# A change to a kernel

A Trainium2 kernel in Tile for eight cores. Each change is traced through the code before it is run; then its result is given, and at the end why.

## The inputs

From the reference program:

~~~python
kernel_name = 'mk_decoder_postln_d1_seqx_r4_5ae26f'
~~~

The reference program's inputs, by name, type and shape, before any split over the cores:

~~~text
x: bfloat16 [16, 112, 256]
ctx_768: bfloat16 [16, 375, 192]
L0_attn_Wq: bfloat16 [256, 256]
L0_attn_Wk: bfloat16 [256, 64]
L0_attn_Wv: bfloat16 [256, 64]
L0_attn_Wo: bfloat16 [256, 256]
L0_xattn_Wq: bfloat16 [256, 1024]
L0_xattn_Wk: bfloat16 [192, 1024]
L0_xattn_Wv: bfloat16 [192, 1024]
L0_xattn_Wout: bfloat16 [1024, 256]
L0_xattn_bout: bfloat16 [256]
L0_ffn_W1: bfloat16 [1024, 256]
L0_ffn_b1: bfloat16 [1024]
L0_ffn_W2: bfloat16 [256, 1024]
L0_ffn_b2: bfloat16 [256]
~~~

## The kernel

This version passes the check below.

~~~python
import concourse.bass as bass
from concourse import mybir
FP = mybir.dt.float32
BF = mybir.dt.bfloat16
AF = mybir.ActivationFunctionType
ALU = mybir.AluOpType
ENG = mybir.EngineType
ALL8 = ("core_a", "core_b", "hbm")
NKEY = 6000
NKT = 47
XSCALE = 1.5 / (128 ** 0.5)
CHUNKS = [3, 3, 3, 3, 2]
QT0 = [0, 3, 6, 9, 12]
UNITS = [([0, 1], 96, 0), ([2, 3], 96, 96), ([4], 32, 192)]
def input_shard_spec():
    return {
        "x": (ALL8, None, None),
        "ctx_768": (ALL8, None, None),
        "L0_xattn_Wq": (None, ALL8),
        "L0_xattn_Wk": (None, ALL8),
        "L0_xattn_Wv": (None, ALL8),
    }
def kernel(tc, ins, outs):
    nc = tc.nc
    with (
        tc.sbuf_pool(name="const", bufs=1) as cp,
        tc.sbuf_pool(name="pp", bufs=3) as pp,
        tc.sbuf_pool(name="small", bufs=2) as sm,
        tc.psum_pool(name="ps", bufs=3) as ps,
        tc.psum_pool(name="om", bufs=1) as pom,
    ):
        def const(name, shape, dt=BF):
            return cp.tile(shape, dt, name=name)
        CA = const("CA", [128, 2, 8, 375])
        CB = const("CB", [128, 8, 375])
        XG = [const(f"XG{b}", [128, 8, 2, 112]) for b in range(2)]
        OG = [const(f"OG{u}", [128, 8, t]) for u, (_, t, _) in enumerate(UNITS)]
        FG = [const(f"FG{u}", [t, 8, 256]) for u, (_, t, _) in enumerate(UNITS)]
        shared = [CA, CB, *XG, *OG, *FG]
        with tc.collective(
            replica_groups=[list(range(8))], shared_outs=[t[:] for t in shared], sems=14
        ) as cc:
            sems = list(cc.sems)
            def gather(dst, src):
                s = sems.pop(0)
                inc = cc.remote_dma_broadcast_einops(dst, src, remote_sem=s, repeat="R p f -> S p R f")
                cc.wait_inc(s, inc, acquire=[dst])
            def a2a(dst, src):
                s = sems.pop(0)
                inc = cc.remote_dma_broadcast_einops(dst, src, remote_sem=s, rearrange="R p (S f) -> S p R f")
                cc.wait_inc(s, inc, acquire=[dst])
            with tc.manual_schedule(engines={ENG.PE, ENG.DVE, ENG.Activation, ENG.Pool}):
                _body(tc, nc, ins, outs[0], const, pp, sm, ps, pom, CA, CB, XG, OG, FG, gather, a2a)
def _body(tc, nc, ins, out, const, pp, sm, ps, pom, CA, CB, XG, OG, FG, gather, a2a):
    mm = nc.tensor.matmul
    cl = const("cl", [125, 6, 192])
    ctx_v = ins["ctx_768"].rearrange("b s c -> (b s) c").rearrange("(p i) c -> p i c", i=6)
    nc.scalar.dma_start(out=cl[:], in_=ctx_v)
    xs = const("xs", [112, 2, 256])
    nc.sync.dma_start(out=xs[:], in_=ins["x"].rearrange("b t e -> t b e"))
    wq = const("wq", [128, 2, 256])
    nc.sync.dma_start(out=wq[:], in_=ins["L0_attn_Wq"].rearrange("(k p) n -> p k n", p=128))
    wk = const("wk", [128, 2, 64])
    nc.sync.dma_start(out=wk[:], in_=ins["L0_attn_Wk"].rearrange("(k p) n -> p k n", p=128))
    wv = const("wv", [128, 2, 64])
    nc.sync.dma_start(out=wv[:], in_=ins["L0_attn_Wv"].rearrange("(k p) n -> p k n", p=128))
    ident = const("ident", [128, 128])
    nc.gpsimd.memset(ident[:], 0.0)
    nc.gpsimd.affine_select(
        out=ident[:], in_=ident[:], compare_op=ALU.not_equal, fill=1.0, base=0,
        pattern=[[-1, 128]], channel_multiplier=1,
    )
    wkx = const("wkx", [128, 3, 128])
    wvx = const("wvx", [128, 4, 128])
    for t, n in ((wkx, "L0_xattn_Wk"), (wvx, "L0_xattn_Wv")):
        nc.gpsimd.memset(t[64:128, 1, :], 0.0)
        nc.gpsimd.memset(t[0:64, 2, :], 0.0)
        nc.sync.dma_start(out=t[:, 0, :], in_=ins[n][0:128, :])
        nc.sync.dma_start(out=t[0:64, 1, :], in_=ins[n][128:192, :])
        nc.sync.dma_start(out=t[64:128, 2, :], in_=ins[n][128:192, :])
    nc.gpsimd.tensor_copy(wvx[0:64, 3, :], wvx[0:64, 1, :])
    nc.gpsimd.tensor_copy(wvx[64:128, 3, :], wvx[64:128, 2, :])
    wo = const("wo", [128, 2, 256])
    nc.sync.dma_start(out=wo[:], in_=ins["L0_attn_Wo"].rearrange("(k p) n -> p k n", p=128))
    wqx = const("wqx", [128, 2, 128])
    nc.sync.dma_start(out=wqx[:], in_=ins["L0_xattn_Wq"].rearrange("(k p) n -> p k n", p=128))
    w1 = const("w1", [128, 8, 256])
    nc.sync.dma_start(out=w1[:], in_=ins["L0_ffn_W1"].rearrange("(k p) n -> p k n", p=128))
    w2 = const("w2", [128, 2, 1024])
    nc.sync.dma_start(out=w2[:], in_=ins["L0_ffn_W2"].rearrange("(k p) n -> p k n", p=128))
    wout = const("wout", [128, 8, 256])
    nc.sync.dma_start(out=wout[:], in_=ins["L0_xattn_Wout"].rearrange("(h p) n -> p h n", p=128))
    warm = const("warm", [1, 2], FP)
    nc.vector.memset(warm[:], 0.0)
    nc.scalar.activation(warm[:], warm[:], AF.Exp)
    wkp = const("wkp", [128, 2, 4, 32])
    nc.vector.memset(wkp[:], 0.0)
    wqp = const("wqp", [128, 2, 4, 4, 32])
    nc.vector.memset(wqp[:], 0.0)
    CBf = CB[:].rearrange("p r k -> p (r k)")
    CAf = CA[:].rearrange("p x r k -> p (x r k)")
    neghalf = const("neghalf", [128, 1], FP)
    nc.gpsimd.memset(neghalf[:], -0.5)
    va = const("va", [112, 2, 4, 17])
    nc.gpsimd.memset(va[:, :, :, 16:17], 1.0)
    V = const("V", [128, NKT, 129])
    nc.gpsimd.memset(V[:, :, 128:129], 1.0)
    ones_sq = const("ones_sq", [128, 128], FP)
    nc.gpsimd.memset(ones_sq[:], 1.0)
    b1p = const("b1p", [128, 128])
    b2p = const("b2p", [128, 256])
    bop = const("bop", [128, 256])
    for t in (b1p, b2p, bop):
        nc.gpsimd.memset(t[:], 0.0)
    nc.sync.dma_start(out=b1p[0:8, :], in_=ins["L0_ffn_b1"].rearrange("(f p) -> f p", p=128))
    nc.sync.dma_start(out=b2p[0:1, :], in_=ins["L0_ffn_b2"][:].unsqueeze(0))
    nc.sync.dma_start(out=bop[0:1, :], in_=ins["L0_xattn_bout"][:].unsqueeze(0))
    sel = const("sel", [128, 8, 96])
    e0 = const("e0", [128, 96])
    OM = [pom.tile([128, 512], FP, name=f"om{i}") for i in range(2)]
    mcur = [OM[1], OM[0]]
    def mbank(dt=FP):
        return mcur[0][:] if dt == FP else mcur[0][:].bitcast(dt)
    def obank(dt=FP):
        return mcur[1][:] if dt == FP else mcur[1][:].bitcast(dt)
    def ln_a(src, t):
        st = sm.tile([128, 6], FP, name="st")
        nc.vector.bn_stats(st[:t], src)
        mv = sm.tile([128, 2], FP, name="mv")
        nc.vector.bn_aggr(mv[:t], st[:t])
        ve = sm.tile([128, 1], FP, name="ve")
        nc.vector.tensor_scalar(ve[:t], mv[:t, 1:2], 1e-5, None, op0=ALU.add)
        rs = sm.tile([128, 1], FP, name="rs")
        nc.gpsimd.tensor_tensor(rs[:t], ve[:t], neghalf[:t], op=ALU.pow)
        return mv, rs
    def ln_b(src, t, dst, mvrs):
        mv, rs = mvrs
        nc.vector.tensor_scalar(dst, src, mv[:t, 0:1], rs[:t], op0=ALU.subtract, op1=ALU.mult)
    def ln(src, t, dst):
        ln_b(src, t, dst, ln_a(src, t))
    la = [const(f"la{p}", [128, 3, 125]) for p in range(2)]
    lb = const("lb", [128, 3, 125])
    clf = cl[:].rearrange("p i c -> p (i c)")
    for p in range(2):
        ct = ps.tile([128, 2, 1024], BF, name="s")
        for i in range(3):
            nc.tensor.transpose(ct[:, 0, i * 126 : i * 126 + 125], cl[:, 3 * p + i, 0:128], ident[:125, :125])
        for i in range(3):
            c0 = (3 * p + i) * 192 + (128 if p == 0 else 64)
            nc.tensor.transpose(ct[:, 1, i * 126 : i * 126 + 125], clf[:, c0 : c0 + 128], ident[:125, :125])
        r = slice(64 * p, 64 * p + 64)
        nc.vector.tensor_copy(la[p][:], ct[:, 0, 0:378].rearrange("p (i k) -> p i k", k=126)[:, :, 0:125])
        nc.scalar.copy(lb[r], ct[r, 1, 0:378].rearrange("p (i k) -> p i k", k=126)[:, :, 0:125])
        gather(CA[:, p], la[p][:].rearrange("p i k -> p (i k)"))
    gather(CB[:], lb[:].rearrange("p i k -> p (i k)"))
    for e in range(2):
        nc.vector.tensor_copy(wqp[:, e, :, :, 0:16], wq[:, e, :].rearrange("p (g j d) -> p j g d", g=4, j=4))
    nc.vector.tensor_copy(wkp[:, :, :, 0:16], wk[:].rearrange("p e (g d) -> p e g d", g=4))
    xT = const("xT", [128, 2, 224])
    xt = mbank(BF)[:, 0:448].rearrange("p (e t) -> p e t", e=2)
    for b in range(2):
        for e in range(2):
            nc.tensor.transpose(xt[:, e, b * 112 : b * 112 + 112], xs[:, b, e * 128 : e * 128 + 128], ident[:112, :112])
    nc.vector.tensor_copy(xT[:], xt)
    kv = obank()
    for e in range(2):
        mm(kv[:, 0:224], lhsT=wkp[:, e].rearrange("p g d -> p (g d)"), rhs=xT[:, e, :], start=e == 0, stop=e == 1)
    qs = ps.tile([128, 2, 512], FP, name="s")
    for j in range(4):
        for e in range(2):
            mm(qs[:, j // 2, (j % 2) * 224 : (j % 2) * 224 + 224],
               lhsT=wqp[:, e, j].rearrange("p g d -> p (g d)"), rhs=xT[:, e, :], start=e == 0, stop=e == 1)
    for b in range(2):
        for e in range(2):
            mm(kv[:112, 224 + 64 * b : 288 + 64 * b], lhsT=xT[:, e, b * 112 : b * 112 + 112], rhs=wv[:, e, :],
               start=e == 0, stop=e == 1)
    kT = const("kT", [128, 224])
    nc.scalar.copy(kT[:], kv[:, 0:224])
    qT = const("qT", [128, 4, 224])
    nc.vector.tensor_copy(qT[:, 0:2, :], qs[:, 0, 0:448].rearrange("p (j t) -> p j t", j=2))
    nc.scalar.copy(qT[:, 2:4, :], qs[:, 1, 0:448].rearrange("p (j t) -> p j t", j=2))
    nc.vector.tensor_copy(va[:, :, :, 0:16], kv[:112, 224:352].rearrange("p (b g d) -> p b g d", b=2, g=4))
    x1T = const("x1T", [128, 2, 2, 112])
    PT = []
    def self_s(b):
        P = pp.tile([112, 4, 4, 112], BF, name="PT")
        for gp in range(2):
            s = ps.tile([112, 2, 512], FP, name="s")
            for gi in range(2):
                g = 2 * gp + gi
                mm(s[:, gi, 0:448], lhsT=kT[32 * g : 32 * g + 16, b * 112 : b * 112 + 112],
                   rhs=qT[32 * g : 32 * g + 16, :, b * 112 : b * 112 + 112], start=True, stop=True)
            nc.scalar.activation(P[:, 2 * gp : 2 * gp + 2], s[:, :, 0:448].rearrange("p g (j t) -> p g j t", j=4),
                                 AF.Exp, scale=0.25)
        PT.append(P)
    AVT = []
    def self_av(b):
        if not AVT:
            AVT.append(ps.tile([112, 2, 512], FP, name="s"))
        o = AVT[0][:, b, 0:272].rearrange("p (h d) -> p h d", h=16)
        for h in range(16):
            mm(o[:, h, :], lhsT=PT[b][:, h // 4, h % 4, :], rhs=va[:, b, h // 4, :], start=True, stop=True)
        rec = sm.tile([112, 16], FP, name="rec")
        nc.vector.reciprocal(rec[:], o[:, :, 16])
        on = sm.tile([112, 16, 16], BF, name="on")
        nc.vector.tensor_tensor(on[:], o[:, :, 0:16], rec[:].unsqueeze(2).to_broadcast([112, 16, 16]), op=ALU.mult)
        return on
    def self_o(b, on):
        ot = mbank(BF)[:, 0:224].rearrange("p (e t) -> p e t", e=2)
        for e in range(2):
            nc.tensor.transpose(ot[:, e, :], on[:].rearrange("p h d -> p (h d)")[:, e * 128 : e * 128 + 128], ident[:112, :112])
        oT = sm.tile([128, 2, 112], BF, name="oT")
        nc.vector.tensor_copy(oT[:], ot)
        return oT
    def self_y(b, oT):
        y = obank()[:112, 256 * b : 256 * b + 256]
        for e in range(2):
            mm(y[:, e * 128 : e * 128 + 128], lhsT=xT[:, e, b * 112 : b * 112 + 112], rhs=ident[:], start=e == 0,
               stop=False, skip_group_check=True)
        for e in range(2):
            mm(y, lhsT=oT[:, e, :], rhs=wo[:, e, :], start=False, stop=e == 1, skip_group_check=True)
        return y
    def self_n(y, st):
        x1 = sm.tile([112, 256], BF, name="x1")
        ln_b(y, 112, x1[:], st)
        return x1
    def self_t(b, x1):
        t = mbank(BF)[:, 0:224].rearrange("p (e t) -> p e t", e=2)
        for e in range(2):
            nc.tensor.transpose(t[:, e, :], x1[:, e * 128 : e * 128 + 128], ident[:112, :112])
        nc.vector.tensor_copy(x1T[:, b], t)
        gather(XG[b][:].rearrange("p R e t -> p R (e t)"), x1T[:, b].rearrange("p e t -> p (e t)"))
    w1T = const("w1T", [128, 2, 1024])
    w2T = const("w2T", [128, 8, 256])
    KT = const("KT", [128, NKEY])
    ev = [0]
    def evac(dst, src):
        ev[0] += 1
        if ev[0] > 5 and ev[0] % 2:
            nc.vector.tensor_copy(dst, src)
        else:
            nc.scalar.copy(dst, src)
    def k_proj(g):
        s = ps.tile([128, 2, 512], FP, name="s")
        for i in range(2):
            c0 = (2 * g + i) * 500
            h = c0 // 3000
            mm(s[:, i, 0:500], lhsT=wkx[:, 0, :], rhs=CAf[:, c0 : c0 + 500], start=True, stop=False)
            mm(s[:, i, 0:500], lhsT=wkx[:, 1 + h, :], rhs=CBf[:, c0 - 3000 * h : c0 - 3000 * h + 500], start=False, stop=True)
        evac(KT[:, g * 1000 : g * 1000 + 1000].rearrange("p (i k) -> p i k", i=2), s[:, :, 0:500])
    def v_proj(g):
        s = ps.tile([128, 2, 4, 128], FP, name="s")
        kts = list(range(8 * g, min(8 * g + 8, NKT)))
        for i, kt in enumerate(kts):
            c0 = kt * 128
            n = min(128, NKEY - c0)
            d = s[:, i // 4, i % 4, :]
            mm(d[:n], lhsT=CAf[:, c0 : c0 + n], rhs=wvx[:, 0, :], start=True, stop=False)
            if c0 < 3000 < c0 + n:
                z = const("cbmix", [128, n])
                nc.gpsimd.memset(z[:], 0.0)
                nc.gpsimd.tensor_copy(z[0:64, 0 : 3000 - c0], CBf[0:64, c0:3000])
                nc.gpsimd.tensor_copy(z[64:128, 3000 - c0 : n], CBf[64:128, 0 : c0 + n - 3000])
                mm(d[:n], lhsT=z[:], rhs=wvx[:, 3, :], start=False, stop=True)
            else:
                h = c0 // 3000
                mm(d[:n], lhsT=CBf[:, c0 - 3000 * h : c0 - 3000 * h + n], rhs=wvx[:, 1 + h, :], start=False, stop=True)
        nf = len([kt for kt in kts if kt < NKT - 1])
        src = s[:].rearrange("p a b d -> p (a b) d")
        evac(V[:, 8 * g : 8 * g + nf, 0:128], src[:, 0:nf, :])
        if nf < len(kts):
            nc.vector.tensor_copy(V[:112, NKT - 1, 0:128], src[:112, nf, :])
    self_s(0)
    self_s(1)
    on0 = self_av(0)
    k_proj(0)
    oT0 = self_o(0, on0)
    on1 = self_av(1)
    y0 = self_y(0, oT0)
    st0 = ln_a(y0, 112)
    k_proj(1)
    oT1 = self_o(1, on1)
    v_proj(0)
    y1 = self_y(1, oT1)
    x10 = self_n(y0, st0)
    st1 = ln_a(y1, 112)
    v_proj(1)
    self_t(0, x10)
    x11 = self_n(y1, st1)
    k_proj(2)
    self_t(1, x11)
    v_proj(2)
    QT = const("QT", [128, 14, 8, 16])
    def q_proj(b, rg, tile):
        for e in range(2):
            mm(tile, lhsT=wqx[:, e, :], rhs=XG[b][:, rg * 4 : rg * 4 + 4, e, :], start=e == 0, stop=e == 1)
        src = tile.rearrange("p (r j t) -> p r j t", r=4, j=7)
        for r in range(4):
            nc.vector.tensor_copy(QT[:, b * 7 : b * 7 + 7, rg * 4 + r, :], src[:, r])
    for g in range(3, 6):
        k_proj(g)
        v_proj(g)
        if g == 3:
            s = ps.tile([128, 2, 512], FP, name="s")
            for rg in range(2):
                q_proj(0, rg, s[:, rg, 0:448])
    wabs = const("wabs", [128, 2], FP)
    def w_thr(i):
        w = (w1, w2)[i][:].rearrange("p a b -> p (a b)")
        nc.vector.tensor_reduce(wabs[:, i : i + 1], w, axis=mybir.AxisListType.X, op=ALU.add, apply_absolute_value=True)
    def w_consts():
        nc.vector.tensor_copy(sel[:], ident[:, 0:8].unsqueeze(2).to_broadcast([128, 8, 96]))
        nc.vector.tensor_copy(e0[:], ident[:, 0:1].to_broadcast([128, 96]))
    wt = [const(f"wt{i}", [128, 2048]) for i in range(2)]
    w1t = wt[0][:].rearrange("p (k f) -> p k f", k=2)
    w2t = wt[1][:].rearrange("p (f d) -> p f d", f=8)
    def w_tern():
        tot = mbank()[:, 0:2]
        mm(tot, lhsT=ones_sq[:], rhs=wabs[:], start=True, stop=True)
        thr = const("thr", [128, 2], FP)
        nc.vector.tensor_scalar(thr[:], tot, 1.0 / 262144.0, 1e-8, op0=ALU.mult, op1=ALU.max)
        tp = const("tp", [128, 2], FP)
        nc.vector.tensor_scalar(tp[:], thr[:], 0.5, None, op0=ALU.mult)
        tn = const("tn", [128, 2], FP)
        nc.vector.tensor_scalar(tn[:], thr[:], -0.5, None, op0=ALU.mult)
        for i, w in enumerate((w1T, w2T)):
            wf = w[:].rearrange("p a b -> p (a b)")
            a = const(f"wa{i}", [128, 2048])
            nc.vector.tensor_scalar(a[:], wf, tp[:, i : i + 1], -1.0, op0=ALU.is_gt, op1=ALU.add)
            nc.vector.scalar_tensor_tensor(wt[i][:], wf, tn[:, i : i + 1], a[:], op0=ALU.is_ge, op1=ALU.add)
    X1U, X2, X2T, HT, PRE = {}, {}, {}, {}, {}
    def u_gather(u):
        chs, t, t0 = UNITS[u]
        lh = const(f"x1u{u}", [128, 2, t])
        o = 0
        a = t0
        while a < t0 + t:
            b = a // 112
            z = min(t0 + t, (b + 1) * 112)
            nc.gpsimd.tensor_copy(lh[:, :, o : o + z - a], x1T[:, b, :, a - b * 112 : z - b * 112])
            o += z - a
            a = z
        X1U[u] = lh
    def wout_pre(u, m):
        chs, t, t0 = UNITS[u]
        mm(m[:t], lhsT=e0[:, :t], rhs=bop[:], start=True, stop=False, skip_group_check=True)
        for e in range(2):
            mm(m[:t, e * 128 : e * 128 + 128], lhsT=X1U[u][:, e, :], rhs=ident[:], start=False, stop=False,
               skip_group_check=True)
    def wout_main(u, m):
        chs, t, t0 = UNITS[u]
        for h in range(8):
            mm(m[:t], lhsT=OG[u][:, h, :], rhs=wout[:, h, :], start=False, stop=h == 7, skip_group_check=True)
        x2 = sm.tile([128, 256], BF, name="x2")
        ln(m[:t], t, x2[:t])
        X2[u] = x2
    def u_wout(u):
        m = mbank()[:, 0:256]
        wout_pre(u, m)
        wout_main(u, m)
    def u_x2t(u):
        chs, t, t0 = UNITS[u]
        mt = mbank(BF)[:, 0:256].rearrange("p (e t) -> p e t", e=2)
        for e in range(2):
            nc.tensor.transpose(mt[:, e, :t], X2[u][:t, e * 128 : e * 128 + 128], ident[:t, :t])
        X2T[u] = const(f"x2T{u}", [128, 2, t])
        nc.vector.tensor_copy(X2T[u][:], mt[:, :, :t])
    def ffn1_pre(u, f0, nf, hp):
        t = UNITS[u][1]
        mm(hp, lhsT=b1p[:], rhs=sel[:, f0 : f0 + nf, 0:t], start=True, stop=False, skip_group_check=True)
    def ffn1_main(u, f0, nf, hp):
        t = UNITS[u][1]
        for i in range(nf):
            f = f0 + i
            for e in range(2):
                mm(hp[:, i * t : i * t + t], lhsT=w1t[:, e, f * 128 : f * 128 + 128], rhs=X2T[u][:, e, :], start=False,
                   stop=i == nf - 1 and e == 1, skip_group_check=True)
    def u_ffn1(u, f0, nf):
        t = UNITS[u][1]
        if u not in PRE:
            PRE[u] = const(f"pre{u}", [128, 8, t], FP)
        hp = mbank()[:, 0 : nf * t]
        ffn1_pre(u, f0, nf, hp)
        ffn1_main(u, f0, nf, hp)
        nc.vector.tensor_copy(PRE[u][:, f0 : f0 + nf, :], hp.rearrange("p (f t) -> p f t", f=nf))
    def ffn2_pre(u, m):
        t = UNITS[u][1]
        mm(m[:t], lhsT=e0[:, :t], rhs=b2p[:], start=True, stop=False, skip_group_check=True)
        for e in range(2):
            mm(m[:t, e * 128 : e * 128 + 128], lhsT=X2T[u][:, e, :], rhs=ident[:], start=False, stop=False,
               skip_group_check=True)
    def ffn2_main(u, m):
        chs, t, t0 = UNITS[u]
        for f in range(8):
            mm(m[:t], lhsT=HT[u][:, f, :], rhs=w2t[:, f, :], start=False, stop=f == 7, skip_group_check=True)
        y = const(f"y3{u}", [t, 256])
        ln(m[:t], t, y[:])
        gather(FG[u][:], y[:])
        nc.sync.dma_start(out=out.rearrange("(R b) t e -> (b t) R e", b=2)[t0 : t0 + t], in_=FG[u][:])
    steps = []
    for c, n in enumerate(CHUNKS):
        for k in range(0, NKT, 2):
            steps.append((c, list(range(k, min(k + 2, NKT)))))
    Pt = {}
    ON = {}
    def do_s(i):
        c, kts = steps[i]
        w = CHUNKS[c] * 128
        s = ps.tile([128, 2, 512], FP, name="s")
        kn = 128
        for j, kt in enumerate(kts):
            kn = min(128, NKEY - kt * 128)
            mm(s[:kn, j, 0:w], lhsT=KT[:, kt * 128 : kt * 128 + kn],
               rhs=QT[:, QT0[c] : QT0[c] + CHUNKS[c]].rearrange("p j r t -> p (j r t)"), start=True, stop=True)
        p = pp.tile([128, 2, 384], BF, name="p")
        nc.scalar.activation(p[:kn, 0 : len(kts), 0:w], s[:kn, 0 : len(kts), 0:w], AF.Exp, scale=XSCALE)
        Pt[i] = p
    def do_av(i):
        c, kts = steps[i]
        n = CHUNKS[c]
        if kts[0] == 0:
            mcur[0], mcur[1] = OM[(c + 1) % 2], OM[c % 2]
        o = obank()[:, 0:387].rearrange("p (q d) -> p q d", q=3)
        p = Pt.pop(i)
        for j, kt in enumerate(kts):
            kn = min(128, NKEY - kt * 128)
            for q in range(n):
                mm(o[:, q, :], lhsT=p[:kn, j, q * 128 : q * 128 + 128], rhs=V[:kn, kt, :],
                   start=kt == 0 and q == 0, stop=kt == NKT - 1 and q == n - 1, skip_group_check=True)
        if kts[-1] == NKT - 1:
            rec = sm.tile([128, 3], FP, name="recx")
            nc.vector.reciprocal(rec[:, 0:n], o[:, 0:n, 128])
            on = sm.tile([128, 3, 128], BF, name="onx")
            nc.vector.tensor_tensor(on[:, 0:n], o[:, 0:n, 0:128], rec[:, 0:n].unsqueeze(2).to_broadcast([128, n, 128]),
                                    op=ALU.mult)
            ON[c] = on
    def c_send(c, bank=None):
        n = CHUNKS[c]
        t = (mbank(BF) if bank is None else bank)[:, 0:384].rearrange("p (q k) -> p q k", q=3)
        for q in range(n):
            nc.tensor.transpose(t[:, q, :], ON[c][:, q, :], ident[:])
        ot = sm.tile([128, 8, n, 16], BF, name=f"otx{n}")
        nc.vector.tensor_copy(ot[:].rearrange("p r q t -> p q r t"), t[:, 0:n, :].rearrange("p q (r t) -> p q r t", r=8))
        u = c // 2
        o = (c % 2) * 48
        a2a(OG[u][:, :, o : o + n * 16], ot[:].rearrange("p r n t -> p r (n t)").rearrange("p r x -> p (r x)"))
    hooks = {}
    def at(c, k, f, *a):
        hooks.setdefault((c, k), []).append((f, a))
    def q1(rg):
        q_proj(1, rg, mbank()[:, 0:448])
    def w_tm(k):
        t = mbank(BF)
        if k < 2:
            for f in range(8):
                nc.tensor.transpose(t[:, f * 128 : f * 128 + 128], w1[:, f, k * 128 : k * 128 + 128], ident[:])
            nc.vector.tensor_copy(w1T[:, k, :], t)
        else:
            k -= 2
            for f in range(8):
                nc.tensor.transpose(t[:, f * 128 : f * 128 + 128], w2[:, k, f * 128 : f * 128 + 128], ident[:])
            nc.vector.tensor_copy(w2T[:, :, k * 128 : k * 128 + 128], t.rearrange("p (f d) -> p f d", f=8))
    at(0, 4, q1, 0)
    at(0, 7, q1, 1)
    for k in range(4):
        at(0, 10 + 2 * k, w_tm, k)
    at(0, 9, w_consts)
    at(0, 11, w_thr, 0)
    at(0, 13, w_thr, 1)
    at(0, 20, w_tern)
    for u in range(3):
        at(1, 10 + u, u_gather, u)
    for c in range(4):
        at(c + 1, 3, c_send, c)
    for u, c in ((0, 2), (1, 4)):
        at(c, 10, u_wout, u)
        at(c, 13, u_x2t, u)
        at(c, 15, u_ffn1, u, 0, 4)
        at(c, 18, u_ffn1, u, 4, 4)
    do_s(0)
    do_s(1)
    for i in range(len(steps)):
        if i + 2 < len(steps):
            do_s(i + 2)
        do_av(i)
        c, kts = steps[i]
        for f, a in hooks.get((c, kts[0] // 2), []):
            f(*a)
    c_send(4)
    for u in range(2):
        HT[u] = const(f"hT{u}", [128, 8, UNITS[u][1]])
        nc.scalar.activation(HT[u][:], PRE[u][:], AF.Gelu)
    tb = ps.tile([128, 2, 512], FP, name="s")
    for u in range(2):
        ffn2_pre(u, tb[:, u, 0:256])
    tb2 = ps.tile([128, 2, 512], FP, name="s")
    wout_pre(2, tb2[:, 0, 0:256])
    ffn1_pre(2, 0, 8, tb2[:, 1, 0:256])
    for u in range(2):
        ffn2_main(u, tb[:, u, 0:256])
    wout_main(2, tb2[:, 0, 0:256])
    u_x2t(2)
    ffn1_main(2, 0, 8, tb2[:, 1, 0:256])
    HT[2] = const("hT2", [128, 8, 32])
    nc.scalar.activation(HT[2][:], tb2[:, 1, 0:256].rearrange("p (f t) -> p f t", f=8), AF.Gelu)
    tb3 = ps.tile([128, 2, 512], FP, name="s")
    ffn2_pre(2, tb3[:, 0, 0:256])
    ffn2_main(2, tb3[:, 0, 0:256])
~~~

## The check

Each version is built for the chip and then run in the instruction-level simulator with its race detector on. The run must end, and the outputs must be finite and agree with the reference within bounds. A version can fail by a data race, a semaphore race, a deadlock, NaN or inf, wrong values, a read of memory that it has not written, or a refusal by the build. The simulator fills memory that was never written with NaN and refuses most reads of bytes that still belong to an earlier tile. Tile gives a tile its slot at its first write; tiles of one tag take their slots in the order in which the code first writes them, while other ready work may be reordered; a deadlock over slots is found when the kernel is built. The race detector takes semaphore waits and drains, with what follows from them, as order. Queue order serves between TensorE's matmuls and transposes, except in the row-tile case below; on another engine it does not order a compute instruction's write after an earlier compute instruction's read, whatever the distance. It also counts as data races, when nothing orders them, two engines on one PSUM bank and 32-partition quadrant, reads included; two matmuls from different row tiles of one tiling mode into one bank and quadrant; and two Pool instructions in which different Q7 cores both read or both write the same 16 partitions, the cores being counted from each operand's start partition. A wait on an engine's compute instruction covers its earlier compute instructions. Most reads of SBUF or PSUM bytes last written under another tensor's name are refused, padding included.

## Change 1, to the kernel above

~~~diff
--- before.py
+++ after.py
@@ -9,6 +9,8 @@
 NKEY = 6000
 NKT = 47
 XSCALE = 1.5 / (128 ** 0.5)
+KP = [384, 366]
+KSPLIT = 8 * KP[0]
 CHUNKS = [3, 3, 3, 3, 2]
 QT0 = [0, 3, 6, 9, 12]
 UNITS = [([0, 1], 96, 0), ([2, 3], 96, 96), ([4], 32, 192)]
@@ -31,14 +33,14 @@
     ):
         def const(name, shape, dt=BF):
             return cp.tile(shape, dt, name=name)
-        CA = const("CA", [128, 2, 8, 375])
-        CB = const("CB", [128, 8, 375])
+        CA = const("CA", [128, NKEY])
+        CB = const("CB", [128, 8 * KP[0]])
         XG = [const(f"XG{b}", [128, 8, 2, 112]) for b in range(2)]
         OG = [const(f"OG{u}", [128, 8, t]) for u, (_, t, _) in enumerate(UNITS)]
         FG = [const(f"FG{u}", [t, 8, 256]) for u, (_, t, _) in enumerate(UNITS)]
         shared = [CA, CB, *XG, *OG, *FG]
         with tc.collective(
-            replica_groups=[list(range(8))], shared_outs=[t[:] for t in shared], sems=14
+            replica_groups=[list(range(8))], shared_outs=[t[:] for t in shared], sems=15
         ) as cc:
             sems = list(cc.sems)
             def gather(dst, src):
@@ -53,43 +55,46 @@
                 _body(tc, nc, ins, outs[0], const, pp, sm, ps, pom, CA, CB, XG, OG, FG, gather, a2a)
 def _body(tc, nc, ins, out, const, pp, sm, ps, pom, CA, CB, XG, OG, FG, gather, a2a):
     mm = nc.tensor.matmul
-    cl = const("cl", [125, 6, 192])
-    ctx_v = ins["ctx_768"].rearrange("b s c -> (b s) c").rearrange("(p i) c -> p i c", i=6)
-    nc.scalar.dma_start(out=cl[:], in_=ctx_v)
+    cl = [const(f"cl{p}", [128, 640]) for p in range(2)]
+    ctx_f = ins["ctx_768"].rearrange("b s c -> (b s) c")
     xs = const("xs", [112, 2, 256])
+    wq = const("wq", [128, 2, 256])
+    wk = const("wk", [128, 2, 64])
+    wv = const("wv", [128, 2, 64])
+    wkx = const("wkx", [128, 3, 128])
+    wvx = const("wvx", [128, 3, 128])
+    wo = const("wo", [128, 2, 256])
+    wqx = const("wqx", [128, 2, 128])
+    w1 = const("w1", [128, 8, 256])
+    w2 = const("w2", [128, 2, 1024])
+    wout = const("wout", [128, 8, 256])
+    k0 = 0
+    for p in range(2):
+        r = KP[p] // 3
+        eng = (nc.sync, nc.scalar)[p]
+        eng.dma_start(out=cl[p][:r, 0:576], in_=ctx_f[k0 : k0 + KP[p], :].rearrange("(p i) c -> p (i c)", i=3))
+        k0 += KP[p]
     nc.sync.dma_start(out=xs[:], in_=ins["x"].rearrange("b t e -> t b e"))
-    wq = const("wq", [128, 2, 256])
+    nc.scalar.dma_start(out=w1[:], in_=ins["L0_ffn_W1"].rearrange("(k p) n -> p k n", p=128))
     nc.sync.dma_start(out=wq[:], in_=ins["L0_attn_Wq"].rearrange("(k p) n -> p k n", p=128))
-    wk = const("wk", [128, 2, 64])
     nc.sync.dma_start(out=wk[:], in_=ins["L0_attn_Wk"].rearrange("(k p) n -> p k n", p=128))
-    wv = const("wv", [128, 2, 64])
     nc.sync.dma_start(out=wv[:], in_=ins["L0_attn_Wv"].rearrange("(k p) n -> p k n", p=128))
+    for t, n in ((wkx, "L0_xattn_Wk"), (wvx, "L0_xattn_Wv")):
+        nc.sync.dma_start(out=t[:, 0, :], in_=ins[n][0:128, :])
+        nc.sync.dma_start(out=t[0:64, 1, :], in_=ins[n][128:192, :])
+        nc.sync.dma_start(out=t[64:128, 2, :], in_=ins[n][128:192, :])
+    nc.sync.dma_start(out=wo[:], in_=ins["L0_attn_Wo"].rearrange("(k p) n -> p k n", p=128))
+    nc.sync.dma_start(out=wqx[:], in_=ins["L0_xattn_Wq"].rearrange("(k p) n -> p k n", p=128))
     ident = const("ident", [128, 128])
     nc.gpsimd.memset(ident[:], 0.0)
     nc.gpsimd.affine_select(
         out=ident[:], in_=ident[:], compare_op=ALU.not_equal, fill=1.0, base=0,
         pattern=[[-1, 128]], channel_multiplier=1,
     )
-    wkx = const("wkx", [128, 3, 128])
-    wvx = const("wvx", [128, 4, 128])
-    for t, n in ((wkx, "L0_xattn_Wk"), (wvx, "L0_xattn_Wv")):
+    nc.gpsimd.memset(cl[0][:, 576:640], 0.0)
+    for t in (wkx, wvx):
         nc.gpsimd.memset(t[64:128, 1, :], 0.0)
         nc.gpsimd.memset(t[0:64, 2, :], 0.0)
-        nc.sync.dma_start(out=t[:, 0, :], in_=ins[n][0:128, :])
-        nc.sync.dma_start(out=t[0:64, 1, :], in_=ins[n][128:192, :])
-        nc.sync.dma_start(out=t[64:128, 2, :], in_=ins[n][128:192, :])
-    nc.gpsimd.tensor_copy(wvx[0:64, 3, :], wvx[0:64, 1, :])
-    nc.gpsimd.tensor_copy(wvx[64:128, 3, :], wvx[64:128, 2, :])
-    wo = const("wo", [128, 2, 256])
-    nc.sync.dma_start(out=wo[:], in_=ins["L0_attn_Wo"].rearrange("(k p) n -> p k n", p=128))
-    wqx = const("wqx", [128, 2, 128])
-    nc.sync.dma_start(out=wqx[:], in_=ins["L0_xattn_Wq"].rearrange("(k p) n -> p k n", p=128))
-    w1 = const("w1", [128, 8, 256])
-    nc.sync.dma_start(out=w1[:], in_=ins["L0_ffn_W1"].rearrange("(k p) n -> p k n", p=128))
-    w2 = const("w2", [128, 2, 1024])
-    nc.sync.dma_start(out=w2[:], in_=ins["L0_ffn_W2"].rearrange("(k p) n -> p k n", p=128))
-    wout = const("wout", [128, 8, 256])
-    nc.sync.dma_start(out=wout[:], in_=ins["L0_xattn_Wout"].rearrange("(h p) n -> p h n", p=128))
     warm = const("warm", [1, 2], FP)
     nc.vector.memset(warm[:], 0.0)
     nc.scalar.activation(warm[:], warm[:], AF.Exp)
@@ -97,10 +102,6 @@
     nc.vector.memset(wkp[:], 0.0)
     wqp = const("wqp", [128, 2, 4, 4, 32])
     nc.vector.memset(wqp[:], 0.0)
-    CBf = CB[:].rearrange("p r k -> p (r k)")
-    CAf = CA[:].rearrange("p x r k -> p (x r k)")
-    neghalf = const("neghalf", [128, 1], FP)
-    nc.gpsimd.memset(neghalf[:], -0.5)
     va = const("va", [112, 2, 4, 17])
     nc.gpsimd.memset(va[:, :, :, 16:17], 1.0)
     V = const("V", [128, NKT, 129])
@@ -112,11 +113,18 @@
     bop = const("bop", [128, 256])
     for t in (b1p, b2p, bop):
         nc.gpsimd.memset(t[:], 0.0)
-    nc.sync.dma_start(out=b1p[0:8, :], in_=ins["L0_ffn_b1"].rearrange("(f p) -> f p", p=128))
-    nc.sync.dma_start(out=b2p[0:1, :], in_=ins["L0_ffn_b2"][:].unsqueeze(0))
-    nc.sync.dma_start(out=bop[0:1, :], in_=ins["L0_xattn_bout"][:].unsqueeze(0))
+    def late_loads():
+        for t in (w2, wout):
+            nc.vector.memset(t[0:1, 0, 0:2], 0.0)
+        nc.sync.dma_start(out=w2[:], in_=ins["L0_ffn_W2"].rearrange("(k p) n -> p k n", p=128))
+        nc.sync.dma_start(out=wout[:], in_=ins["L0_xattn_Wout"].rearrange("(h p) n -> p h n", p=128))
+        nc.sync.dma_start(out=b1p[0:8, :], in_=ins["L0_ffn_b1"].rearrange("(f p) -> f p", p=128))
+        nc.sync.dma_start(out=b2p[0:1, :], in_=ins["L0_ffn_b2"][:].unsqueeze(0))
+        nc.sync.dma_start(out=bop[0:1, :], in_=ins["L0_xattn_bout"][:].unsqueeze(0))
     sel = const("sel", [128, 8, 96])
     e0 = const("e0", [128, 96])
+    neghalf = const("neghalf", [128, 1], FP)
+    nc.gpsimd.memset(neghalf[:], -0.5)
     OM = [pom.tile([128, 512], FP, name=f"om{i}") for i in range(2)]
     mcur = [OM[1], OM[0]]
     def mbank(dt=FP):
@@ -128,9 +136,9 @@
         nc.vector.bn_stats(st[:t], src)
         mv = sm.tile([128, 2], FP, name="mv")
         nc.vector.bn_aggr(mv[:t], st[:t])
+        rs = sm.tile([128, 1], FP, name="rs")
         ve = sm.tile([128, 1], FP, name="ve")
         nc.vector.tensor_scalar(ve[:t], mv[:t, 1:2], 1e-5, None, op0=ALU.add)
-        rs = sm.tile([128, 1], FP, name="rs")
         nc.gpsimd.tensor_tensor(rs[:t], ve[:t], neghalf[:t], op=ALU.pow)
         return mv, rs
     def ln_b(src, t, dst, mvrs):
@@ -138,21 +146,25 @@
         nc.vector.tensor_scalar(dst, src, mv[:t, 0:1], rs[:t], op0=ALU.subtract, op1=ALU.mult)
     def ln(src, t, dst):
         ln_b(src, t, dst, ln_a(src, t))
-    la = [const(f"la{p}", [128, 3, 125]) for p in range(2)]
-    lb = const("lb", [128, 3, 125])
-    clf = cl[:].rearrange("p i c -> p (i c)")
+    la = [const(f"la{p}", [128, KP[p]]) for p in range(2)]
+    lb = const("lb", [128, KP[0]])
     for p in range(2):
+        r = KP[p] // 3
         ct = ps.tile([128, 2, 1024], BF, name="s")
         for i in range(3):
-            nc.tensor.transpose(ct[:, 0, i * 126 : i * 126 + 125], cl[:, 3 * p + i, 0:128], ident[:125, :125])
+            nc.tensor.transpose(ct[:, 0, i * r : i * r + r], cl[p][:r, i * 192 : i * 192 + 128], ident[:r, :r])
         for i in range(3):
-            c0 = (3 * p + i) * 192 + (128 if p == 0 else 64)
-            nc.tensor.transpose(ct[:, 1, i * 126 : i * 126 + 125], clf[:, c0 : c0 + 128], ident[:125, :125])
-        r = slice(64 * p, 64 * p + 64)
-        nc.vector.tensor_copy(la[p][:], ct[:, 0, 0:378].rearrange("p (i k) -> p i k", k=126)[:, :, 0:125])
-        nc.scalar.copy(lb[r], ct[r, 1, 0:378].rearrange("p (i k) -> p i k", k=126)[:, :, 0:125])
-        gather(CA[:, p], la[p][:].rearrange("p i k -> p (i k)"))
-    gather(CB[:], lb[:].rearrange("p i k -> p (i k)"))
+            c0 = i * 192 + (128 if p == 0 else 64)
+            nc.tensor.transpose(ct[:, 1, i * r : i * r + r], cl[p][:r, c0 : c0 + 128], ident[:r, :r])
+        h = slice(64 * p, 64 * p + 64)
+        nc.vector.tensor_copy(la[p][:], ct[:, 0, 0 : KP[p]])
+        nc.scalar.copy(lb[h, 0 : KP[p]], ct[h, 1, 0 : KP[p]])
+    CAv = [CA[:, 0:KSPLIT].rearrange("p (r k) -> p r k", r=8), CA[:, KSPLIT:NKEY].rearrange("p (r k) -> p r k", r=8)]
+    CBv = [CB[64 * p : 64 * p + 64, 0 : 8 * KP[p]].rearrange("p (r k) -> p r k", r=8) for p in range(2)]
+    gather(CAv[0], la[0][:])
+    gather(CBv[0], lb[0:64, 0 : KP[0]])
+    gather(CBv[1], lb[64:128, 0 : KP[1]])
+    gather(CAv[1], la[1][:])
     for e in range(2):
         nc.vector.tensor_copy(wqp[:, e, :, :, 0:16], wq[:, e, :].rearrange("p (g j d) -> p j g d", g=4, j=4))
     nc.vector.tensor_copy(wkp[:, :, :, 0:16], wk[:].rearrange("p e (g d) -> p e g d", g=4))
@@ -232,6 +244,16 @@
         gather(XG[b][:].rearrange("p R e t -> p R (e t)"), x1T[:, b].rearrange("p e t -> p (e t)"))
     w1T = const("w1T", [128, 2, 1024])
     w2T = const("w2T", [128, 8, 256])
+    def w_tr(k, t, eng):
+        if k < 2:
+            for f in range(8):
+                nc.tensor.transpose(t[:, f * 128 : f * 128 + 128], w1[:, f, k * 128 : k * 128 + 128], ident[:])
+            eng(w1T[:, k, :], t)
+        else:
+            k -= 2
+            for f in range(8):
+                nc.tensor.transpose(t[:, f * 128 : f * 128 + 128], w2[:, k, f * 128 : f * 128 + 128], ident[:])
+            eng(w2T[:, :, k * 128 : k * 128 + 128], t.rearrange("p (f d) -> p f d", f=8))
     KT = const("KT", [128, NKEY])
     ev = [0]
     def evac(dst, src):
@@ -240,14 +262,19 @@
             nc.vector.tensor_copy(dst, src)
         else:
             nc.scalar.copy(dst, src)
+    def proj_cols(c0, n):
+        h = 0 if c0 < KSPLIT else 1
+        return ((CA[:, c0 : c0 + n], 0), (CB[:, c0 - h * KSPLIT : c0 - h * KSPLIT + n], 1 + h))
     def k_proj(g):
         s = ps.tile([128, 2, 512], FP, name="s")
+        w = 0
         for i in range(2):
-            c0 = (2 * g + i) * 500
-            h = c0 // 3000
-            mm(s[:, i, 0:500], lhsT=wkx[:, 0, :], rhs=CAf[:, c0 : c0 + 500], start=True, stop=False)
-            mm(s[:, i, 0:500], lhsT=wkx[:, 1 + h, :], rhs=CBf[:, c0 - 3000 * h : c0 - 3000 * h + 500], start=False, stop=True)
-        evac(KT[:, g * 1000 : g * 1000 + 1000].rearrange("p (i k) -> p i k", i=2), s[:, :, 0:500])
+            c0 = (2 * g + i) * 512
+            n = min(512, NKEY - c0)
+            w += n
+            for k, (r, wi) in enumerate(proj_cols(c0, n)):
+                mm(s[:, i, 0:n], lhsT=wkx[:, wi, :], rhs=r, start=k == 0, stop=k == 1)
+        evac(KT[:, g * 1024 : g * 1024 + w], s[:].rearrange("p i k -> p (i k)")[:, 0:w])
     def v_proj(g):
         s = ps.tile([128, 2, 4, 128], FP, name="s")
         kts = list(range(8 * g, min(8 * g + 8, NKT)))
@@ -255,27 +282,22 @@
             c0 = kt * 128
             n = min(128, NKEY - c0)
             d = s[:, i // 4, i % 4, :]
-            mm(d[:n], lhsT=CAf[:, c0 : c0 + n], rhs=wvx[:, 0, :], start=True, stop=False)
-            if c0 < 3000 < c0 + n:
-                z = const("cbmix", [128, n])
-                nc.gpsimd.memset(z[:], 0.0)
-                nc.gpsimd.tensor_copy(z[0:64, 0 : 3000 - c0], CBf[0:64, c0:3000])
-                nc.gpsimd.tensor_copy(z[64:128, 3000 - c0 : n], CBf[64:128, 0 : c0 + n - 3000])
-                mm(d[:n], lhsT=z[:], rhs=wvx[:, 3, :], start=False, stop=True)
-            else:
-                h = c0 // 3000
-                mm(d[:n], lhsT=CBf[:, c0 - 3000 * h : c0 - 3000 * h + n], rhs=wvx[:, 1 + h, :], start=False, stop=True)
+            for k, (r, wi) in enumerate(proj_cols(c0, n)):
+                mm(d[:n], lhsT=r, rhs=wvx[:, wi, :], start=k == 0, stop=k == 1)
         nf = len([kt for kt in kts if kt < NKT - 1])
         src = s[:].rearrange("p a b d -> p (a b) d")
         evac(V[:, 8 * g : 8 * g + nf, 0:128], src[:, 0:nf, :])
         if nf < len(kts):
             nc.vector.tensor_copy(V[:112, NKT - 1, 0:128], src[:112, nf, :])
     self_s(0)
+    w_tr(0, obank(BF), nc.vector.tensor_copy)
     self_s(1)
+    late_loads()
     on0 = self_av(0)
-    k_proj(0)
+    w_tr(1, obank(BF), nc.vector.tensor_copy)
     oT0 = self_o(0, on0)
     on1 = self_av(1)
+    k_proj(0)
     y0 = self_y(0, oT0)
     st0 = ln_a(y0, 112)
     k_proj(1)
@@ -314,20 +336,23 @@
     wt = [const(f"wt{i}", [128, 2048]) for i in range(2)]
     w1t = wt[0][:].rearrange("p (k f) -> p k f", k=2)
     w2t = wt[1][:].rearrange("p (f d) -> p f d", f=8)
-    def w_tern():
+    tpn = []
+    def w_thr2():
         tot = mbank()[:, 0:2]
         mm(tot, lhsT=ones_sq[:], rhs=wabs[:], start=True, stop=True)
         thr = const("thr", [128, 2], FP)
         nc.vector.tensor_scalar(thr[:], tot, 1.0 / 262144.0, 1e-8, op0=ALU.mult, op1=ALU.max)
-        tp = const("tp", [128, 2], FP)
-        nc.vector.tensor_scalar(tp[:], thr[:], 0.5, None, op0=ALU.mult)
-        tn = const("tn", [128, 2], FP)
-        nc.vector.tensor_scalar(tn[:], thr[:], -0.5, None, op0=ALU.mult)
-        for i, w in enumerate((w1T, w2T)):
-            wf = w[:].rearrange("p a b -> p (a b)")
-            a = const(f"wa{i}", [128, 2048])
-            nc.vector.tensor_scalar(a[:], wf, tp[:, i : i + 1], -1.0, op0=ALU.is_gt, op1=ALU.add)
-            nc.vector.scalar_tensor_tensor(wt[i][:], wf, tn[:, i : i + 1], a[:], op0=ALU.is_ge, op1=ALU.add)
+        for v in (0.5, -0.5):
+            t = const("tp" if v > 0 else "tn", [128, 2], FP)
+            nc.vector.tensor_scalar(t[:], thr[:], v, None, op0=ALU.mult)
+            tpn.append(t)
+        tpn.append([const(f"wa{i}", [128, 2048]) for i in range(2)])
+    def w_tern(i, q):
+        c = slice(q * 512, q * 512 + 512)
+        wf = (w1T, w2T)[i][:].rearrange("p a b -> p (a b)")
+        tp, tn, wa = tpn
+        nc.vector.tensor_scalar(wa[i][:, c], wf[:, c], tp[:, i : i + 1], -1.0, op0=ALU.is_gt, op1=ALU.add)
+        nc.vector.scalar_tensor_tensor(wt[i][:, c], wf[:, c], tn[:, i : i + 1], wa[i][:, c], op0=ALU.is_ge, op1=ALU.add)
     X1U, X2, X2T, HT, PRE = {}, {}, {}, {}, {}
     def u_gather(u):
         chs, t, t0 = UNITS[u]
@@ -351,13 +376,17 @@
         chs, t, t0 = UNITS[u]
         for h in range(8):
             mm(m[:t], lhsT=OG[u][:, h, :], rhs=wout[:, h, :], start=False, stop=h == 7, skip_group_check=True)
+        return ln_a(m[:t], t)
+    def wout_post(u, m, st):
+        t = UNITS[u][1]
         x2 = sm.tile([128, 256], BF, name="x2")
-        ln(m[:t], t, x2[:t])
+        ln_b(m[:t], t, x2[:t], st)
         X2[u] = x2
     def u_wout(u):
         m = mbank()[:, 0:256]
         wout_pre(u, m)
-        wout_main(u, m)
+        st = wout_main(u, m)
+        wout_post(u, m, st)
     def u_x2t(u):
         chs, t, t0 = UNITS[u]
         mt = mbank(BF)[:, 0:256].rearrange("p (e t) -> p e t", e=2)
@@ -393,8 +422,11 @@
         chs, t, t0 = UNITS[u]
         for f in range(8):
             mm(m[:t], lhsT=HT[u][:, f, :], rhs=w2t[:, f, :], start=False, stop=f == 7, skip_group_check=True)
+        return ln_a(m[:t], t)
+    def unit_out(u, m, st):
+        chs, t, t0 = UNITS[u]
         y = const(f"y3{u}", [t, 256])
-        ln(m[:t], t, y[:])
+        ln_b(m[:t], t, y[:], st)
         gather(FG[u][:], y[:])
         nc.sync.dma_start(out=out.rearrange("(R b) t e -> (b t) R e", b=2)[t0 : t0 + t], in_=FG[u][:])
     steps = []
@@ -450,24 +482,18 @@
     def q1(rg):
         q_proj(1, rg, mbank()[:, 0:448])
     def w_tm(k):
-        t = mbank(BF)
-        if k < 2:
-            for f in range(8):
-                nc.tensor.transpose(t[:, f * 128 : f * 128 + 128], w1[:, f, k * 128 : k * 128 + 128], ident[:])
-            nc.vector.tensor_copy(w1T[:, k, :], t)
-        else:
-            k -= 2
-            for f in range(8):
-                nc.tensor.transpose(t[:, f * 128 : f * 128 + 128], w2[:, k, f * 128 : f * 128 + 128], ident[:])
-            nc.vector.tensor_copy(w2T[:, :, k * 128 : k * 128 + 128], t.rearrange("p (f d) -> p f d", f=8))
+        w_tr(k, mbank(BF), nc.vector.tensor_copy)
     at(0, 4, q1, 0)
     at(0, 7, q1, 1)
-    for k in range(4):
+    for k in range(2, 4):
         at(0, 10 + 2 * k, w_tm, k)
     at(0, 9, w_consts)
     at(0, 11, w_thr, 0)
     at(0, 13, w_thr, 1)
-    at(0, 20, w_tern)
+    at(0, 20, w_thr2)
+    for i in range(2):
+        for q in range(4):
+            at(1, 6 + 8 * i + 2 * q, w_tern, i, q)
     for u in range(3):
         at(1, 10 + u, u_gather, u)
     for c in range(4):
@@ -491,18 +517,23 @@
         HT[u] = const(f"hT{u}", [128, 8, UNITS[u][1]])
         nc.scalar.activation(HT[u][:], PRE[u][:], AF.Gelu)
     tb = ps.tile([128, 2, 512], FP, name="s")
-    for u in range(2):
-        ffn2_pre(u, tb[:, u, 0:256])
     tb2 = ps.tile([128, 2, 512], FP, name="s")
-    wout_pre(2, tb2[:, 0, 0:256])
-    ffn1_pre(2, 0, 8, tb2[:, 1, 0:256])
-    for u in range(2):
-        ffn2_main(u, tb[:, u, 0:256])
-    wout_main(2, tb2[:, 0, 0:256])
+    mA, mB, mC, hC = tb[:, 0, 0:256], tb[:, 1, 0:256], tb2[:, 0, 0:256], tb2[:, 1, 0:256]
+    wout_pre(2, mC)
+    ffn1_pre(2, 0, 8, hC)
+    ffn2_pre(0, mA)
+    ffn2_pre(1, mB)
+    sA = ffn2_main(0, mA)
+    sC = wout_main(2, mC)
+    unit_out(0, mA, sA)
+    ffn2_main_b = ffn2_main(1, mB)
+    wout_post(2, mC, sC)
     u_x2t(2)
-    ffn1_main(2, 0, 8, tb2[:, 1, 0:256])
+    ffn1_main(2, 0, 8, hC)
     HT[2] = const("hT2", [128, 8, 32])
-    nc.scalar.activation(HT[2][:], tb2[:, 1, 0:256].rearrange("p (f t) -> p f t", f=8), AF.Gelu)
+    nc.scalar.activation(HT[2][:], hC.rearrange("p (f t) -> p f t", f=8), AF.Gelu)
+    unit_out(1, mB, ffn2_main_b)
     tb3 = ps.tile([128, 2, 512], FP, name="s")
     ffn2_pre(2, tb3[:, 0, 0:256])
-    ffn2_main(2, tb3[:, 0, 0:256])
+    st = ffn2_main(2, tb3[:, 0, 0:256])
+    unit_out(2, tb3[:, 0, 0:256], st)
~~~

### Trace

1. Hunks in diff order.
 - Constants: `KP = [384, 366]`, `KSPLIT = 3072`.
 - `CA` becomes [128, 6000], `CB` becomes [128, 3072]; `sems` goes from 14 to 15.
 - Loads: two `cl[p]` [128, 640] tiles replace `cl`; `wvx` loses plane 3; DMAs are reordered, `w1` moves to the scalar queue, and `late_loads` holds `w2`, `wout` and the biases.
 - A memset of `cl[0][:, 576:640]` is added; `neghalf` moves down; the `rs`/`ve` tile calls swap.
 - Context transposes use `r` = 128 or 122; four gathers (`CAv`, `CBv`) replace three.
 - `w_tr` is new, with two calls early in `obank`.
 - `k_proj` uses 512-column pieces, `proj_cols` picks operands, and the `cbmix` branch is gone.
 - `w_tern` is split into eight hooks plus `w_thr2`.
 - `ln` is split in `wout_main`/`ffn2_main`, and the tail is reordered over `tb`, `tb2`, `tb3`.

2. Semaphores. Gathers are `CAv[0]`, `CBv[0]`, `CBv[1]`, `CAv[1]` (4), `XG` (2), `a2a` (5) and `FG` (3): 14 pops. The list has 15, and every transfer pops its own semaphore, so no two transfers share one. `sems.pop(0)` closes it.

3. Context loads. For p=0, `r` = 128 and rows 0..383 fill `cl[0][:128, 0:576]`; for p=1, `r` = 122 and rows 384..749 fill `cl[1][:122, 0:576]`. 384+366 = 750, the per-core share of 6000. Does any transpose read past column 576? For p=0, `c0 = i * 192 + 128` gives 128, 320, 512, so the last covers 512..639; `nc.gpsimd.memset(cl[0][:, 576:640], 0.0)` writes 576..639. For p=1, `c0` ends at 448, covering 448..575, all loaded. Closed.

4. Transposes into PSUM. Offsets are `i * r`: 0, 128, 256, then 0, 122, 244. Counts are even and byte offsets 0, 244, 488 are multiples of 4, which satisfies the Trainium skill's PSUM page on 2-byte transposes being written as whole 4-byte words in pairs. The reads `ct[:, 0, 0 : KP[p]]` cover exactly 3*r columns. `la[p]` is written in full. `lb[0:64]` is written to 384 and `lb[64:128]` to 366; each gather reads exactly those widths.

5. Key order. Within a core the column is `i*r + p` for key `3p+i`. The feature halves in `ct[:, 0]` and `ct[:, 1]` use the same column order, and `K` and `V` both come from `CA`/`CB`, so the attention sum is over the same permuted set. For p=0 the wanted features 128..191 land in partitions 0..63; for p=1 the slice starts at 64, so they land in partitions 64..127. This agrees with `h = slice(64 * p, 64 * p + 64)`.

6. Coverage of the gathered buffers. `CA[:, 0:3072]` takes 8*384 columns and `CA[:, 3072:6000]` takes 2928 = 8*366, so `CA` is full. For `CB`, `CBv` is `CB[64 * p : 64 * p + 64, 0 : 8 * KP[p]]`:
 - p=0: partitions 0..63, columns 0..3071, full.
 - p=1: partitions 64..127, columns 0..2927.
Who writes partitions 64..127, columns 2928..3071? `CB` is allocated by `const("CB", [128, 8 * KP[0]])` and its only writers are the two gathers. The Pool memsets cover `ident`, `cl[0]`, `wkx`, `wvx`, `va`, `V`, `ones_sq`, the biases and `neghalf`; none names `CB`. Those 64 x 144 elements have no writer.

7. Is that corner read? `proj_cols` returns `CB[:, c0 - h * KSPLIT : c0 - h * KSPLIT + n]`, all 128 partitions, relying on the zero half of `wkx[:, 1 + h]`.
 - `k_proj(0)`: c0 = 0 and 512, columns to 1023, written on both halves.
 - `k_proj(1)`: columns 1024..2047, written.
 - `k_proj(2)`: i=0 reads 2048..2559, written; i=1 has c0 = 2560, n = 512, h = 0 and reads `CB[:, 2560:3072]`. On partitions 64..127 columns 2928..3071 were never written.
 - `k_proj(5)`, i=1: c0 = 5632, n = 368, h = 1, reads 2560..2927, written on both halves.
So the hole is met only by the first-half keys.

8. Do the zero weights protect it? `wkx[64:128, 1, :]` is zero, but the operand still streams through the array with contraction over 128 partitions. The never-written bytes hold NaN and NaN times 0 is NaN, so `KT` columns 2928..3071 would be NaN for all 128 outputs. The read itself is of memory never written. It needs no particular schedule.

9. The same corner in `v_proj(2)`: kt 22 has c0 = 2816 and reads 2816..2943; kt 23 reads 2944..3071, entirely in the hole for partitions 64..127. There `CB` is the `lhsT`, with the same result. `k_proj(2)` comes first in TensorE order. In the old code `CB` was gathered over 128 partitions and all 3000 columns, so no such hole existed.

10. Remaining projection widths. `k_proj` writes 1024 columns per call and `w` = 880 for g=5, so `KT[:, 5120:6000]` ends at 6000. The split 3072 is 6*512 and 24*128, so no piece straddles it, and dropping `cbmix` and `wvx` plane 3 is consistent.

11. Early `w_tr` in `obank`. `OM[0]` held `kv`; its readers `kT` and `va` are traced before `w_tr(0, ...)`, so Tile orders the overwrite. `self_y(0)` reopens the bank with `start` after `w_tr(1, ...)` is copied out. `w1` is loaded by the scalar DMA. `late_loads` writes two elements of `w2` and `wout` on VectorE, then loads over them; `w2` is first transposed at hook (0, 14). No cycle appears.

12. Ternary hooks. `w_thr2` runs at (0, 20) after `w_thr` at 11 and 13. `w_tern` runs at (1, 6) through (1, 20), and the first `u_ffn1` is at (2, 15). Each 512-column slice of `wa` is written before it is read.

13. Tail. With `bufs=2`, `mv`/`rs` hold `sA` and `sC`; `unit_out(0, mA, sA)` reads `sA` before `ffn2_main(1, mB)` asks for a third slot, and `wout_post` reads `sC` before `unit_out(2, ...)`. `mA`, `mB`, `mC`, `hC` lie in four separate banks. No deadlock over slots.

14. Weighing. The certain fault is the read by `k_proj(2)` of `CB[64:128, 2928:3072]`, which no line writes; it would also spread NaN into `KT` and then `V`. Nothing earlier on the path was found to fail. The forecast is a failure as a read of never-written memory, with NaN as the close second name for the same fault.

Verdict before the run: it reads memory that it has not written, or goes out of bounds (chance of passing: 4 in 100).

### Result

The version read memory that it had not written, or went out of bounds.

~~~text
concourse.bass_interp.WorkerFailure: Worker process crashed during simulation: 1 (exit code 1), 2 (exit code 1), 3 (exit code 1), 4 (exit code 1), 5 (exit code 1), 6 (exit code 1), 7 (exit code 1), 8 (exit code 1)
Worker 1 raised RuntimeError: Attempt to read data for sbuf tensor CB_110 (id: 7) accessed memory that's partially uninitialized
(The other workers' errors are in this exception's `raised`, and on stderr.)
~~~

## Trying a fix

Step 6 found this fault, and steps 7 to 9 its readers. The message's `CB_110` is `CB`: partitions 64..127, columns 2928..3071 are partially uninitialized. A repair must put finite values there before `k_proj(2)`; zeroing only that corner keeps the two-part gathers and full-width operands.

~~~diff
--- before.py
+++ after.py
@@ -103,4 +103,5 @@
     wqp = const("wqp", [128, 2, 4, 4, 32])
     nc.vector.memset(wqp[:], 0.0)
+    nc.vector.memset(CB[64:128, 8 * KP[1] : 8 * KP[0]], 0.0)
     va = const("va", [112, 2, 4, 17])
     nc.gpsimd.memset(va[:, :, :, 16:17], 1.0)
~~~

The memset writes the 144 columns on 64 partitions that no gather names, so zero weights meet zeros and every `CB` operand is written. Its bytes are disjoint from both remote destinations, so a peer's early write cannot race with it. No space or semaphore is added. The remaining risk is a local write to a shared buffer being treated too coarsely, or a fault later in the reordered tail; both look small. Chance of passing: 85 in 100.

The patched version passed the check.

The run confirms that zeroing the corner is enough for this check; the patched version was not run on a chip. The patch cures the fault and gives up no part of the change, at the cost of one small VectorE memset. A Pool memset beside that of `cl[0]` would be another place (not run). The try's "must put finite values there" is too strict: reads that leave the corner out would also remove this fault. "are partially uninitialized" is inexact: the message says that of the memory accessed, while the corner was wholly unwritten.

## Why change 1 failed

The deciding rule, that a matmul's read of unwritten memory is refused whatever weights it meets, comes from the check. Before the change one 128-partition gather wrote every column of `CB`.

On a chip (not run) the corner would hold leftover bytes. Finite leftovers times zero vanish, but a NaN or inf pattern would spoil `KT` columns and, through `v_proj(2)`, `V` rows. Harm depends on what SBUF holds there.

The trace in hindsight. The forecast was right. Step 6 decided it by asking who writes each half of `CB`, step 7 found the reader, and step 8 saw that zero weights do not excuse the read; these steps hold.

Step 13 is incomplete: it leaves out that `wout_post(2, mC, sC)` is issued after `ffn2_main(1, mB)` asks for the third `mv` slot. No deadlock follows, because that request takes the slot of `sA`, whose last reader, `unit_out(0, mA, sA)`, is already issued.

The patched version, with only the memset added, passed, so for this check steps 11 to 13 missed no fault in the early transposes, the ternary hooks or the tail.

To carry over. When a buffer is written in pieces, such as partition halves of unequal width, check that every byte its consumers read has a writer, since zero weights do not make an unwritten operand legal to read.
